# A change to a kernel

A Trainium2 kernel in Tile for eight cores. Each change is traced through the code before it is run; then its result is given, and at the end why.

## The inputs

From the reference program:

~~~python
kernel_name = 'mk_flamingo_gated_d1_seqx_r4_1dc17b'
~~~

The reference program's inputs, by name, type and shape, before any split over the cores:

~~~text
x: bfloat16 [4, 1024, 256]
ctx_1024: bfloat16 [4, 77, 256]
g_xattn: bfloat16 [1]
g_ffn: bfloat16 [1]
L0_xattn_Wq: bfloat16 [256, 256]
L0_xattn_bq: bfloat16 [256]
L0_xattn_Wk: bfloat16 [256, 256]
L0_xattn_bk: bfloat16 [256]
L0_xattn_Wv: bfloat16 [256, 256]
L0_xattn_bv: bfloat16 [256]
L0_xattn_Wo: bfloat16 [256, 256]
L0_xattn_bo: bfloat16 [256]
L0_ffn_w_router: bfloat16 [256, 8]
L0_ffn_w1: bfloat16 [8, 256, 1024]
L0_ffn_b1: bfloat16 [8, 1024]
L0_ffn_w2: bfloat16 [8, 1024, 256]
L0_ffn_b2: bfloat16 [8, 256]
~~~

## The kernel

This version passes the check below.

~~~python
import numpy as np
import ml_dtypes
from concourse import mybir, bass
from concourse.libnrt import PhysicalAddress, get_dma_mask_from_physical, logical_to_physical_core_id
F32 = mybir.dt.float32
BF = mybir.dt.bfloat16
I32 = mybir.dt.int32
U32 = mybir.dt.uint32
AF = mybir.ActivationFunctionType
ALU = mybir.AluOpType
AX = mybir.AxisListType
NG = 2
TT = 2
G = 256
CAP = 256
R = 5
def input_shard_spec():
    return {
        "x": (("core_a", "core_b"), "hbm", None),
        "ctx_1024": (("core_a", "core_b"), None, None),
    }
def _consts():
    ident = np.eye(128, dtype=np.float32)
    iota1 = np.tile(np.arange(1, 257, dtype=np.float32), (128, 1))
    tri = np.triu(np.ones((128, 128), np.float32), 1)
    ones = np.ones((128, 128), np.float32)
    mk = (np.arange(128)[:, None] // 16 == np.arange(8)[None, :]).astype(np.float32)
    r = np.arange(640)
    head = np.where(r < 616, r // 77, -1)
    mv = (head[:, None] == np.arange(128)[None, :] // 16).astype(np.float32)
    md = (head[:, None] == np.arange(8)[None, :]).astype(np.float32)
    mvo = np.concatenate([mv, md], 1).reshape(5, 128, 136).transpose(1, 0, 2).reshape(128, 680)
    i8 = np.tile(np.arange(8, dtype=np.float32), (128, 1))
    rest = np.concatenate([iota1, tri, ones, mvo, i8], 1)
    return np.concatenate([ident, mk], 1).astype(ml_dtypes.bfloat16), rest.astype(ml_dtypes.bfloat16)
def kernel(tc, ins, outs):
    nc = tc.nc
    V = nc.vector
    S = nc.scalar
    T = nc.tensor
    PL = nc.gpsimd
    out = outs[0]
    ET = mybir.EngineType
    id_np, rest_np = _consts()
    id_d = nc.inline_tensor(id_np, "k_ident")
    rest_d = nc.inline_tensor(rest_np, "k_rest")
    CW = rest_np.shape[1]
    with (
        tc.sbuf_pool(name="sb", bufs=1) as sb,
        tc.sbuf_pool(name="rot", bufs=2) as rot,
        tc.sbuf_pool(name="rot3", bufs=4) as rot3,
        tc.psum_pool(name="ps", bufs=1) as ps,
    ):
        banks = [ps.tile([128, 512], F32, name=f"bk{i}") for i in range(8)]
        use = {"list": list(range(8)), "i": 0}
        def phase(lst):
            use["list"], use["i"] = lst, 0
        def view(b, shape, dt):
            n = int(np.prod(shape[1:]))
            ap = banks[b][:] if dt == F32 else banks[b][:].bitcast(dt)
            ap = ap[:, 0:n]
            return ap.rearrange("p (a b) -> p a b", a=shape[1]) if len(shape) == 3 else ap
        def pb(shape, dt):
            b = use["list"][use["i"] % len(use["list"])]
            use["i"] += 1
            return view(b, shape, dt)
        zb = sb.tile([128, 512], BF, name="zb")
        V.memset(zb[:], 0.0)
        for _ in range(8):
            T.matmul(banks[7][:], lhsT=zb[:, 0:128], rhs=zb[:], start=True, stop=True)
        x_sb = sb.tile([128, 4, 256], BF, name="x_sb")
        xv = ins["x"][:, :, :].flatten().rearrange("(p t f) -> p t f", p=128, t=4)
        wnat = {}
        for nm in ("Wk", "Wq", "Wv", "Wo"):
            wnat[nm] = sb.tile([128, 2, 256], BF, name=f"{nm}_nat")
        def ldw(nm, eng):
            eng.dma_start(out=wnat[nm][:], in_=ins[f"L0_xattn_{nm}"][:, :].rearrange("(a p) f -> p a f", p=128))
        brow = sb.tile([8, 128], BF, name="brow")
        brow_src = {}
        def ldb(i, eng):
            nm = ("bq", "bk", "bv", "bo")[i]
            eng.dma_start(out=brow[2 * i : 2 * i + 2, :], in_=ins[f"L0_xattn_{nm}"][:].rearrange("(a p) -> a p", a=2))
        c1_sb = sb.tile([128, 136], BF, name="c1_sb")
        ctx_sb = sb.tile([77, 256], BF, name="ctx_sb")
        c_sb = sb.tile([128, CW], BF, name="c_sb")
        g_b = sb.tile([128, 2], BF, name="g_b")
        bo_b = sb.tile([128, 256], BF, name="bo_b")
        wr = sb.tile([128, 2, 8], BF, name="wr")
        nc.scalar.dma_start(out=c1_sb[:], in_=id_d[:, :])
        nc.sync.dma_start(out=x_sb[:, 0:2, :], in_=xv[:, 0:2, :])
        ldb(1, PL)
        nc.scalar.dma_start(out=ctx_sb[:], in_=ins["ctx_1024"][0, :, :])
        ldw("Wk", nc.sync)
        ldb(0, PL)
        ldw("Wq", nc.scalar)
        ldb(2, PL)
        ldb(3, PL)
        ldw("Wv", nc.sync)
        nc.scalar.dma_start(out=c_sb[:], in_=rest_d[:, :])
        nc.sync.dma_start(out=x_sb[:, 2:4, :], in_=xv[:, 2:4, :])
        PL.dma_start(out=g_b[:, 0:1], in_=ins["g_xattn"][:].partition_broadcast(128))
        PL.dma_start(out=g_b[:, 1:2], in_=ins["g_ffn"][:].partition_broadcast(128))
        ldw("Wo", nc.sync)
        nc.sync.dma_start(out=wr[:], in_=ins["L0_ffn_w_router"][:, :].rearrange("(a p) f -> p a f", p=128))
        nc.sync.dma_start(out=bo_b[:], in_=ins["L0_xattn_bo"][:].partition_broadcast(128))
        ident = c1_sb[:, 0:128]
        mk = c1_sb[:, 128:136]
        kblk = sb.tile([128, 2, 640], BF, name="kblk")
        ctxr = sb.tile([128, 2, 640], BF, name="ctxr")
        b1p = sb.tile([128, 1024], BF, name="b1p")
        b2p = sb.tile([128, 256], BF, name="b2p")
        PL.memset(ctxr[:, :, 616:640], 0.0)
        PL.memset(kblk[:, :, 616:640], 0.0)
        PL.memset(b1p[:], 0.0)
        PL.memset(b2p[:], 0.0)
        nc.sync.dma_start(out=b1p[0:8, :], in_=ins["L0_ffn_b1"][:, :])
        nc.sync.dma_start(out=b2p[0:8, :], in_=ins["L0_ffn_b2"][:, :])
        w1 = []
        w2 = []
        for e in range(8):
            a = sb.tile([128, 2, 1024], BF, name=f"w1_{e}")
            nc.sync.dma_start(out=a[:], in_=ins["L0_ffn_w1"][e, :, :].rearrange("(a p) f -> p a f", p=128))
            b = sb.tile([128, 8, 256], BF, name=f"w2_{e}")
            nc.sync.dma_start(out=b[:], in_=ins["L0_ffn_w2"][e, :, :].rearrange("(a p) f -> p a f", p=128))
            w1.append(a)
            w2.append(b)
        o = 0
        iota1 = c_sb[:, o : o + 256]; o += 256
        tri = c_sb[:, o : o + 128]; o += 128
        ones = c_sb[:, o : o + 128]; o += 128
        mvo = c_sb[:, o : o + 680].rearrange("p (r f) -> p r f", r=5); o += 680
        iota8 = c_sb[:, o : o + 8]; o += 8
        xg = [sb.tile([128, 2, CAP], BF, name=f"xg{i}") for i in range(2)]
        hT = [sb.tile([128, 8, CAP], BF, name=f"hT{i}") for i in range(2)]
        oT = [sb.tile([128, 2, CAP], BF, name=f"oT{i}") for i in range(2)]
        every = sb.tile([128, 8, 1024], BF, name="every")
        def fills():
            for tl in oT:
                PL.memset(tl[:], 0.0)
        wT = {nm: sb.tile([128, 2, 256], BF, name=f"{nm}T") for nm in ("Wk", "Wv", "Wq", "Wo")}
        def wtrans(nm):
            pt = pb([128, 2, 256], BF)
            for k in range(2):
                for a in range(2):
                    T.transpose(pt[:, k, a * 128 : (a + 1) * 128], wnat[nm][:, a, k * 128 : (k + 1) * 128], ident)
            S.copy(wT[nm][:], pt[:])
        x1 = sb.tile([128, 4, 256], F32, name="x1")
        xp = sb.tile([128, 4, 256], F32, name="xp")
        xn2b = sb.tile([128, 4, 256], BF, name="xn2b")
        P = sb.tile([128, 4, 8, CAP], BF, name="P")
        fin = sb.tile([128, 4, 256], BF, name="fin")
        cnt = sb.tile([1, NG, 16], I32, name="cnt")
        st = {}
        gf = sb.tile([128, 2], F32, name="gf")
        tgx = gf[:, 0:1]
        tgf = gf[:, 1:2]
        bf32 = sb.tile([128, 8], F32, name="bf32")
        bcol = sb.tile([128, 8], BF, name="bcol")
        vo = sb.tile([128, 2, R, 136], BF, name="vo")
        def prep_g():
            V.tensor_scalar(gf[:], g_b[:], 40.0, None, ALU.min)
            S.activation(gf[:], gf[:], AF.Exp, scale=2.0)
            V.tensor_scalar(gf[:], gf[:], 1.0, None, ALU.add)
            V.reciprocal(gf[:], gf[:])
            V.tensor_scalar(gf[:], gf[:], -2.0, 1.0, ALU.mult, ALU.add)
        mhalf = sb.tile([128, TT], F32, name="mhalf")
        V.memset(mhalf[:], -0.5)
        def rstd_pool(var, tag):
            y = rot.tile([128, TT], F32, name=f"y{tag}")
            V.tensor_scalar(y[:], var, 1e-5, None, ALU.add)
            PL.tensor_tensor(y[:], y[:], mhalf[:], ALU.pow)
            return y
        def prep_ctx():
            pt = pb([128, 2, 128], BF)
            for k in range(2):
                T.transpose(pt[:, k, 0:77], ctx_sb[:, k * 128 : (k + 1) * 128], ident[0:77, 0:77])
            for k in range(2):
                V.tensor_copy(
                    ctxr[:, k, 0:616].rearrange("p (h t) -> p h t", h=8),
                    pt[:, k, 0:77].unsqueeze(1).to_broadcast([128, 8, 77]),
                )
        def prep_bias():
            pt = pb([128, 8], BF)
            T.transpose(pt[:], brow[:], ident[0:8, 0:8])
            S.copy(bf32[:], pt[:])
            S.copy(bcol[:], pt[:])
        def prep_k():
            kps = pb([128, 2, 128], F32)
            for a in range(2):
                for k in range(2):
                    T.matmul(kps[:, a, 0:77], lhsT=wT["Wk"][:, k, a * 128 : (a + 1) * 128], rhs=ctxr[:, k, 0:77], start=(k == 0), stop=(k == 1))
            for a in range(2):
                V.scalar_tensor_tensor(
                    kblk[:, a, 0:616].rearrange("p (h t) -> p h t", h=8),
                    kps[:, a, 0:77].unsqueeze(1).to_broadcast([128, 8, 77]),
                    bf32[:, 2 + a : 3 + a],
                    mk.unsqueeze(2).to_broadcast([128, 8, 77]),
                    ALU.add, ALU.mult,
                )
        def prep_v(a):
            for r0, rn in ((0, 4), (4, 1)):
                vps = pb([128, 4, 128], F32)
                for r in range(r0, r0 + rn):
                    for k in range(2):
                        T.matmul(vps[:, r - r0, :], lhsT=ctxr[:, k, r * 128 : (r + 1) * 128], rhs=wT["Wv"][:, k, a * 128 : (a + 1) * 128], start=(k == 0), stop=(k == 1))
                V.tensor_tensor(vo[:, a, r0 : r0 + rn, 0:128], vps[:, 0:rn, :], mvo[:, r0 : r0 + rn, 0:128], ALU.mult)
        def prep_c():
            cps = pb([128, 256], F32)
            for k in range(2):
                T.matmul(cps[:], lhsT=bcol[:, 4 + k : 5 + k].to_broadcast([128, 128]), rhs=wT["Wo"][:, k, :], start=(k == 0), stop=(k == 1))
            crow = sb.tile([128, 256], F32, name="crow")
            V.tensor_tensor(crow[:], cps[:], bo_b[:], ALU.add)
            PL.tensor_scalar(crow[:], crow[:], tgx, None, ALU.mult)
            for t in range(4):
                PL.tensor_tensor(xp[:, t, :], crow[:], x_sb[:, t, :], ALU.add)
        worh = sb.tile([128, 2, 8], BF, name="worh")
        worl = sb.tile([128, 2, 8], BF, name="worl")
        swr = sb.tile([128, 8], F32, name="swr")
        cwr = sb.tile([128, 8], F32, name="cwr")
        def prep_r1():
            rps = pb([128, 4, 8], F32)
            for j in range(2):
                for k in range(2):
                    T.matmul(rps[:, j, :], lhsT=wnat["Wo"][:, k, j * 128 : (j + 1) * 128], rhs=wr[:, k, :], start=(k == 0), stop=(k == 1))
            worf = sb.tile([128, 2, 8], F32, name="worf")
            V.tensor_scalar(worf[:], rps[:, 0:2, :], tgx, None, ALU.mult)
            V.tensor_copy(worh[:], worf[:])
            V.tensor_tensor(worl[:], worf[:], worh[:], ALU.subtract)
        def prep_r2():
            rps2 = pb([128, 3, 8], F32)
            for k in range(2):
                T.matmul(rps2[:, 0, :], lhsT=ones, rhs=wr[:, k, :], start=(k == 0), stop=(k == 1))
            for k in range(2):
                T.matmul(rps2[:, 1, :], lhsT=bcol[:, 6 + k : 7 + k].to_broadcast([128, 128]), rhs=wr[:, k, :], start=(k == 0), stop=(k == 1))
            for k in range(2):
                for i, w in enumerate((worh, worl)):
                    T.matmul(rps2[:, 2, :], lhsT=bcol[:, 4 + k : 5 + k].to_broadcast([128, 128]), rhs=w[:, k, :], start=(k == 0 and i == 0), stop=(k == 1 and i == 1))
            cw0 = sb.tile([128, 8], F32, name="cw0")
            V.tensor_copy(swr[:], rps2[:, 0, :])
            V.tensor_copy(cw0[:], rps2[:, 1, :])
            V.scalar_tensor_tensor(cwr[:], cw0[:], tgx, rps2[:, 2, :], ALU.mult, ALU.add)
        def a_ln(g):
            t0 = g * TT
            stt = rot.tile([128, TT, 6], F32, name="st")
            mv = rot.tile([128, TT, 2], F32, name="mv")
            for t in range(TT):
                V.bn_stats(stt[:, t, :], x_sb[:, t0 + t, :])
                V.bn_aggr(mv[:, t, :], stt[:, t, :])
            rs = rstd_pool(mv[:, :, 1], "a")
            xn = rot.tile([128, TT, 256], BF, name="xn")
            for t in range(TT):
                V.tensor_scalar(xn[:, t, :], x_sb[:, t0 + t, :], mv[:, t, 0:1], rs[:, t : t + 1], ALU.subtract, ALU.mult)
            st["xn", g] = xn
        def a_q(g):
            xn = st["xn", g]
            xnT = rot.tile([128, 2, G], BF, name="xnT")
            pt = pb([128, 2, G], BF)
            for k in range(2):
                for t in range(TT):
                    T.transpose(pt[:, k, t * 128 : (t + 1) * 128], xn[:, t, k * 128 : (k + 1) * 128], ident)
            V.tensor_copy(xnT[:], pt[:])
            qT = rot.tile([128, 2, G], BF, name="qT")
            qps = pb([128, 2, G], F32)
            for a in range(2):
                for k in range(2):
                    T.matmul(qps[:, a, :], lhsT=wT["Wq"][:, k, a * 128 : (a + 1) * 128], rhs=xnT[:, k, :], start=(k == 0), stop=(k == 1))
            V.tensor_scalar(qT[:, 0, :], qps[:, 0, :], bf32[:, 0:1], None, ALU.add)
            S.activation(qT[:, 1, :], qps[:, 1, :], AF.Identity, bias=bf32[:, 1:2])
            st["qT", g] = qT
            st["E", g] = rot.tile([128, 10, G], BF, name="E")
        def a_s(g, j):
            qT = st["qT", g]
            E = st["E", g]
            sp = pb([128, 2, G], F32)
            for i in range(2):
                a, r = divmod(2 * j + i, 5)
                T.matmul(sp[:, i, :], lhsT=kblk[:, a, r * 128 : (r + 1) * 128], rhs=qT[:, a, :], start=True, stop=True)
            ab = rot.tile([128, 2, G], F32, name="ab")
            if j in (1, 3):
                S.activation(ab[:], sp[:], AF.Abs)
            else:
                V.tensor_scalar(ab[:].bitcast(I32), sp[:].bitcast(I32), 0x7FFFFFFF, None, ALU.bitwise_and)
            S.activation(E[:, 2 * j : 2 * j + 2, :], ab[:], AF.Exp, scale=0.25)
        def a_xT(g):
            t0 = g * TT
            xT = rot.tile([128, 2, G], BF, name="xT")
            pt = pb([128, 2, G], BF)
            for k in range(2):
                for t in range(TT):
                    T.transpose(pt[:, k, t * 128 : (t + 1) * 128], x_sb[:, t0 + t, k * 128 : (k + 1) * 128], ident)
            S.copy(xT[:], pt[:])
            st["xT", g] = xT
        def a_av(g):
            E = st["E", g]
            at = rot.tile([128, TT, 256], BF, name="at")
            for t in range(TT):
                av = pb([128, 2, 136], F32)
                for a in range(2):
                    for r in range(R):
                        T.matmul(av[:, a, :], lhsT=E[:, a * 5 + r, t * 128 : (t + 1) * 128], rhs=vo[:, a, r, :], start=(r == 0), stop=(r == 4))
                rd = rot.tile([128, 2, 8], F32, name="rd")
                V.reciprocal(rd[:], av[:, :, 128:136])
                V.tensor_tensor(
                    at[:, t, :].rearrange("p (a h d) -> p a h d", a=2, h=8),
                    av[:, :, 0:128].rearrange("p a (h d) -> p a h d", h=8),
                    rd[:].unsqueeze(3).to_broadcast([128, 2, 8, 16]),
                    ALU.mult,
                )
            st["at", g] = at
        def a_o(g):
            t0 = g * TT
            at = st["at", g]
            xT = st["xT", g]
            atT = rot.tile([128, 2, G], BF, name="atT")
            pt = pb([128, 2, G], BF)
            for k in range(2):
                for t in range(TT):
                    T.transpose(pt[:, k, t * 128 : (t + 1) * 128], at[:, t, k * 128 : (k + 1) * 128], ident)
            V.tensor_copy(atT[:], pt[:])
            op = pb([128, TT, 256], F32)
            for t in range(TT):
                for k in range(2):
                    T.matmul(op[:, t, :], lhsT=atT[:, k, t * 128 : (t + 1) * 128], rhs=wT["Wo"][:, k, :], start=(k == 0), stop=(k == 1))
            lp = pb([128, TT, 8], F32)
            for t in range(TT):
                ts = slice(t * 128, (t + 1) * 128)
                mm = [(xT, wr), (atT, worh), (atT, worl)]
                for i, (l_, r_) in enumerate(mm):
                    for k in range(2):
                        T.matmul(lp[:, t, :], lhsT=l_[:, k, ts], rhs=r_[:, k, :], start=(i == 0 and k == 0), stop=(i == 2 and k == 1))
            V.scalar_tensor_tensor(x1[:, t0 : t0 + TT, :], op[:], tgx, xp[:, t0 : t0 + TT, :], ALU.mult, ALU.add)
            u = rot.tile([128, TT, 8], F32, name="u")
            V.tensor_tensor(u[:], lp[:], cwr[:].unsqueeze(1).to_broadcast([128, TT, 8]), ALU.add)
            st["u", g] = u
        def a_ln2(g):
            t0 = g * TT
            st2 = rot.tile([128, TT, 6], F32, name="st2")
            mv2 = rot.tile([128, TT, 2], F32, name="mv2")
            for t in range(TT):
                V.bn_stats(st2[:, t, :], x1[:, t0 + t, :])
                V.bn_aggr(mv2[:, t, :], st2[:, t, :])
            rs2 = rstd_pool(mv2[:, :, 1], "b")
            nm2 = rot.tile([128, TT], F32, name="nm2")
            V.tensor_scalar(nm2[:], mv2[:, :, 0], -1.0, None, ALU.mult)
            st["rs2", g] = rs2
            st["nm2", g] = nm2
            st["mv2", g] = mv2
        def a_router1(g):
            t0 = g * TT
            u, nm2, rs2, mv2 = (st[k, g] for k in ("u", "nm2", "rs2", "mv2"))
            m8 = rot.tile([128, TT, 8], F32, name="m8")
            i8 = rot.tile([128, TT, 8], U32, name="i8")
            d = rot.tile([128, TT, 8], F32, name="d")
            for t in range(TT):
                V.scalar_tensor_tensor(u[:, t, :], swr[:], nm2[:, t : t + 1], u[:, t, :], ALU.mult, ALU.add)
                V.max(m8[:, t, :], u[:, t, :])
                V.max_index(i8[:, t, :], m8[:, t, :], u[:, t, :])
                V.tensor_scalar(d[:, t, :], u[:, t, :], m8[:, t, 0:1], rs2[:, t : t + 1], ALU.subtract, ALU.mult)
            ea = rot.tile([128, TT, 8], F32, name="ea")
            th = rot.tile([128, TT, 8], F32, name="th")
            S.activation(th[:], d[:], AF.Tanh, scale=0.5)
            ix = rot.tile([128, TT, 2], F32, name="ix")
            V.tensor_copy(ix[:], i8[:, :, 0:2])
            mask = rot.tile([128, TT, 8], BF, name="mask")
            m2 = rot.tile([128, TT, 8], BF, name="m2")
            for t in range(TT):
                V.tensor_scalar(m2[:, t, :], iota8, ix[:, t, 1:2], None, ALU.is_equal)
                V.scalar_tensor_tensor(mask[:, t, :], iota8, ix[:, t, 0:1], m2[:, t, :], ALU.is_equal, ALU.add)
            pp = pb([128, TT + 1, 8], F32)
            T.matmul(pp[:, 0, :], lhsT=tri, rhs=mask[:, 0, :], start=True, stop=True)
            T.matmul(pp[:, 1, :], lhsT=ones, rhs=mask[:, 0, :], start=True, stop=False)
            T.matmul(pp[:, 1, :], lhsT=tri, rhs=mask[:, 1, :], start=False, stop=True)
            T.matmul(pp[:, 2, :], lhsT=ones, rhs=mask[:, 0, :], start=True, stop=False)
            T.matmul(pp[:, 2, :], lhsT=ones, rhs=mask[:, 1, :], start=False, stop=True)
            V.tensor_scalar(xn2b[:, t0, :], x1[:, t0, :], mv2[:, 0, 0:1], rs2[:, 0:1], ALU.subtract, ALU.mult)
            V.tensor_scalar(xn2b[:, t0 + 1, :], x1[:, t0 + 1, :], mv2[:, 1, 0:1], rs2[:, 1:2], ALU.subtract, ALU.mult)
            pos = rot.tile([128, TT, 8], F32, name="pos")
            V.scalar_tensor_tensor(pos[:], pp[:, 0:TT, :], 1.0, mask[:], ALU.add, ALU.mult)
            V.tensor_scalar(cnt[0:1, g, 0:8], pp[0:1, TT, :], 1.0, None, ALU.max)
            V.tensor_scalar(cnt[0:1, g, 8:16], pp[0:1, TT, :], 128.0, None, ALU.max)
            st["pos", g] = pos
            eb = rot.tile([128, TT, 8], F32, name="eb")
            V.tensor_scalar(eb[:], th[:], -1.0, 1.0, ALU.mult, ALU.add)
            V.reciprocal(eb[:], eb[:])
            V.scalar_tensor_tensor(ea[:], th[:], 1.0, eb[:], ALU.add, ALU.mult)
            sm = rot.tile([128, TT], F32, name="sm")
            V.tensor_reduce(sm[:], ea[:], AX.X, ALU.add)
            V.reciprocal(sm[:], sm[:])
            V.tensor_scalar(sm[:], sm[:], tgf, None, ALU.mult)
            gate = rot.tile([128, TT, 8], BF, name="gate")
            for t in range(TT):
                V.scalar_tensor_tensor(gate[:, t, :], ea[:, t, :], sm[:, t : t + 1], mask[:, t, :], ALU.mult, ALU.mult)
            st["gate", g] = gate
        vsr = [V.shape_register(e) for e in range(16)]
        def shapes_v(g):
            why = "counts are clamped to >= 128 and sum a 0/1 mask over 256 tokens"
            _, vs = nc.values_load_multi_w_load_instructions(cnt[0:1, g, 8:16], engines=(ET.DVE,), min_val=128, max_val=CAP, skip_runtime_bounds_check_because=why)
            for q in range(2):
                V.move_shape(vsr[8 * g + 4 * q : 8 * g + 4 * q + 4], [[(1, vs[4 * q + i]), (1, 1), (1, 1), (1, 1)] for i in range(4)])
        def a_P(g, e):
            t0 = g * TT
            vr = vsr[8 * g + e]
            for t in range(TT):
                if 8 * g + e < 3:
                    V.tensor_scalar(P[:, t0 + t, e, :], iota1, st["pos", g][:, t, e : e + 1], None, ALU.is_equal)
                    continue
                V.tensor_scalar(P[:, t0 + t, e, :].shape_from_register(vr), iota1.shape_from_register(vr), st["pos", g][:, t, e : e + 1], None, ALU.is_equal)
        xps = view(5, [128, 2, CAP], F32)
        ops = view(6, [128, 2, CAP], F32)
        yps = view(7, [128, TT, 256], F32)
        hb = {"i": 0}
        psr = [T.shape_register(e) for e in range(16)]
        zsr = [T.shape_register(16 + e) for e in range(16)]
        asr = [S.shape_register(e) for e in range(16)]
        def shapes(g):
            why = "counts are clamped to >= 1 and sum a 0/1 mask over 256 tokens"
            _, vs = nc.values_load_multi_w_load_instructions(cnt[0:1, g, 0:8], engines=(ET.PE, ET.Activation), min_val=1, max_val=CAP, skip_runtime_bounds_check_because=why)
            for q in range(2):
                T.move_shape(psr[8 * g + 4 * q : 8 * g + 4 * q + 4], [[(1, vs[4 * q + i]), (1, 1), (1, 1), (1, 1)] for i in range(4)])
                T.move_shape(zsr[8 * g + 4 * q : 8 * g + 4 * q + 4], [[(0, vs[4 * q + i]), (1, 1), (1, 1), (1, 1)] for i in range(4)])
                S.move_shape(asr[8 * g + 4 * q : 8 * g + 4 * q + 4], [[(1, vs[4 * q + i]), (CAP, 2), (1, 1), (1, 1)] for i in range(4)])
        def m_gather(i):
            g, e = divmod(i, 8)
            t0 = g * TT
            pr, ar = psr[i], asr[i]
            for k in range(2):
                for t in range(TT):
                    T.matmul(xps[:, k, :].shape_from_register(pr), lhsT=xn2b[:, t0 + t, k * 128 : (k + 1) * 128], rhs=P[:, t0 + t, e, :].shape_from_register(pr), start=(t == 0), stop=(t == TT - 1))
            S.activation(xg[i % 2][:].shape_from_register(ar), xps[:].shape_from_register(ar), AF.Identity)
        def m_w1(i):
            g, e = divmod(i, 8)
            b = i % 2
            pr, ar = psr[i], asr[i]
            for m2_ in range(4):
                hl = (3, 4) if i < 4 else (3, 4, 0)
                hp = view(hl[hb["i"] % len(hl)], [128, 2, CAP], F32)
                hb["i"] += 1
                for mi in range(2):
                    m = m2_ * 2 + mi
                    T.matmul(hp[:, mi, :].shape_from_register(pr), lhsT=b1p[:, m * 128 : (m + 1) * 128], rhs=ident[:, e : e + 1].to_broadcast([128, CAP]).shape_from_register(zsr[i]), start=True, stop=False)
                    for k in range(2):
                        T.matmul(hp[:, mi, :].shape_from_register(pr), lhsT=w1[e][:, k, m * 128 : (m + 1) * 128], rhs=xg[b][:, k, :].shape_from_register(pr), start=False, stop=(k == 1))
                S.activation(hT[b][:, 2 * m2_ : 2 * m2_ + 2, :].shape_from_register(ar), hp[:].shape_from_register(ar), AF.Gelu_apprx_tanh)
        def m_w2(i):
            g, e = divmod(i, 8)
            b = i % 2
            pr, ar = psr[i], asr[i]
            for f in range(2):
                T.matmul(ops[:, f, :].shape_from_register(pr), lhsT=b2p[:, f * 128 : (f + 1) * 128], rhs=ident[:, e : e + 1].to_broadcast([128, CAP]).shape_from_register(zsr[i]), start=True, stop=False)
                for m in range(8):
                    T.matmul(ops[:, f, :].shape_from_register(pr), lhsT=w2[e][:, m, f * 128 : (f + 1) * 128], rhs=hT[b][:, m, :].shape_from_register(pr), start=False, stop=(m == 7))
            S.activation(oT[b][:].shape_from_register(ar), ops[:].shape_from_register(ar), AF.Identity)
        def m_S(i):
            g, e = divmod(i, 8)
            t0 = g * TT
            sps = view(2, [128, 512], F32)
            sv = sps[:, 0:128].bitcast(BF)
            for t in range(TT):
                T.transpose(sv[:, t * 128 : (t + 1) * 128], P[:, t0 + t, e, 0:128], ident)
            for t in range(TT):
                T.matmul(sps[:, 128:129], lhsT=P[:, t0 + t, e, 0:128], rhs=st["gate", g][:, t, e : e + 1], start=(t == 0), stop=(t == TT - 1))
            Sm = rot3.tile([128, 256], BF, name="Sm")
            gs = rot3.tile([128, 1], F32, name="gs")
            V.tensor_copy(Sm[:], sv)
            V.tensor_copy(gs[:], sps[:, 128:129])
            st["S", i] = Sm
            st["gs", i] = gs
        def m_oT(i):
            ots = (view(2, [128, 512], F32)[:, 256:384] if i < 3 else view(1, [128, 512], F32)[:, 0:128]).bitcast(BF)
            for f in range(2):
                T.transpose(ots[:, f * 128 : (f + 1) * 128], oT[i % 2][:, f, 0:128], ident)
            O = rot.tile([128, 256], BF, name="O")
            V.tensor_scalar(O[:], ots[:], st["gs", i][:], None, ALU.mult)
            st["O", i] = O
        def m_scatter(i):
            e = i % 8
            if e == 0:
                T.matmul(yps[:].rearrange("p a b -> p (a b)"), lhsT=ident, rhs=zb[:], start=True, stop=False, skip_group_check=True)
            for t in range(TT):
                T.matmul(yps[:, t, :], lhsT=st["S", i][:, t * 128 : (t + 1) * 128], rhs=st["O", i][:], start=False, stop=(e == 7), skip_group_check=True)
        def m_fin(g):
            t0 = g * TT
            V.tensor_tensor(fin[:, t0 : t0 + TT, :], yps[:], x1[:, t0 : t0 + TT, :], ALU.add)
        prep_ctx()
        a_ln(0)
        prep_bias()
        wtrans("Wk")
        wtrans("Wq")
        prep_k()
        a_q(0)
        for j in range(5):
            a_s(0, j)
        prep_g()
        wtrans("Wv")
        for a in range(2):
            PL.tensor_copy(vo[:, a, :, 128:136], mvo[:, :, 128:136])
        prep_v(0)
        prep_v(1)
        wtrans("Wo")
        a_xT(0)
        prep_c()
        prep_r1()
        prep_r2()
        a_av(0)
        a_ln(1)
        fills()
        phase([0, 1])
        a_q(1)
        for j in range(5):
            a_s(1, j)
        gl = sb.tile([128, 1], BF, name="gl")
        S.activation(gl[:], st["E", 1][:, 9, 0:1], AF.Gelu_apprx_tanh)
        phase([3, 4, 5, 6, 7])
        a_o(0)
        a_ln2(0)
        a_router1(0)
        phase([0, 1])
        PL.memset(every[:, :, :], 0.0)
        for e in range(3):
            a_P(0, e)
        shapes_v(0)
        a_xT(1)
        a_av(1)
        a_o(1)
        a_ln2(1)
        a_router1(1)
        ov = out[:, :, :].flatten().rearrange("(r p f) -> p r f", r=8, p=128)
        recvs = []
        with tc.collective(replica_groups=[list(range(8))], shared_outs=[every[:]], sems=2) as cc:
            def send(g):
                cols = slice(g * 512, g * 512 + 512)
                for arm in tc.SwitchCoreId([ET.Pool], n=256):
                    rank = arm.logical % 8
                    root = logical_to_physical_core_id(arm.logical - rank, arm.node_id_4 & 1, trn_type="TRN2")
                    pa = PhysicalAddress.from_phys(root)
                    if rank == 0:
                        cc.wait_entry_barrier(synchronizes=[every[:, :, cols]])
                        cc.wait_inc(cc.sems[g], sum(recv_counts(arm)), acquire=[every[:, :, cols]])
                    else:
                        cc.remote_dma(
                            every[:, rank, cols], fin[:, 2 * g : 2 * g + 2, :].rearrange("p t f -> p (t f)"),
                            remote_sem=cc.sems[g], pid=pa.pnc, routing_id=pa.rid,
                            dma_engine_mask=get_dma_mask_from_physical(arm.pa.phys, root),
                        )
            def recv_counts(arm):
                base = arm.logical - arm.logical % 8
                ph = [logical_to_physical_core_id(base + r, arm.node_id_4 & 1, trn_type="TRN2") for r in range(8)]
                return [bin(get_dma_mask_from_physical(p, ph[0])).count("1") for p in ph[1:]]
            def store(g):
                cols = slice(g * 512, g * 512 + 512)
                nc.sync.dma_start(out=ov[:, 1:8, cols], in_=every[:, 1:8, cols])
                nc.sync.dma_start(out=ov[:, 0, cols], in_=fin[:, 2 * g : 2 * g + 2, :].rearrange("p t f -> p (t f)"))
            N = 8 * NG
            ms = tc.manual_schedule(engines={ET.PE, ET.Activation, ET.DVE})
            ms.__enter__()
            shapes(0)
            m_gather(0)
            for i in range(N + 2):
                if i < N:
                    m_w1(i)
                    if i + 3 < N:
                        if i + 3 == 8:
                            shapes_v(1)
                        a_P((i + 3) // 8, (i + 3) % 8)
                    m_S(i)
                if i + 1 < N:
                    if (i + 1) % 8 == 0:
                        shapes((i + 1) // 8)
                    m_gather(i + 1)
                if i > 1:
                    m_oT(i - 2)
                if 0 < i <= N:
                    m_w2(i - 1)
                if i > 1:
                    m_scatter(i - 2)
                    if (i - 2) % 8 == 7:
                        m_fin((i - 2) // 8)
                        send((i - 2) // 8)
            ms.__exit__(None, None, None)
            for g in range(NG):
                store(g)
~~~

## The check

Each version is built for the chip and then run in the instruction-level simulator with its race detector on. The run must end, and the outputs must be finite and agree with the reference within bounds. A version can fail by a data race, a semaphore race, a deadlock, NaN or inf, wrong values, a read of memory that it has not written, or a refusal by the build. The simulator fills memory that was never written with NaN and refuses most reads of bytes that still belong to an earlier tile. Tile gives a tile its slot at its first write; tiles of one tag take their slots in the order in which the code first writes them, while other ready work may be reordered; a deadlock over slots is found when the kernel is built. The race detector takes semaphore waits and drains, with what follows from them, as order. Queue order serves between TensorE's matmuls and transposes, except in the row-tile case below; on another engine it does not order a compute instruction's write after an earlier compute instruction's read, whatever the distance. It also counts as data races, when nothing orders them, two engines on one PSUM bank and 32-partition quadrant, reads included; two matmuls from different row tiles of one tiling mode into one bank and quadrant; and two Pool instructions in which different Q7 cores both read or both write the same 16 partitions, the cores being counted from each operand's start partition. A wait on an engine's compute instruction covers its earlier compute instructions. Most reads of SBUF or PSUM bytes last written under another tensor's name are refused, padding included.

## Change 1, to the kernel above

~~~diff
--- before.py
+++ after.py
@@ -50,6 +50,7 @@
         tc.sbuf_pool(name="rot", bufs=2) as rot,
         tc.sbuf_pool(name="rot3", bufs=4) as rot3,
         tc.psum_pool(name="ps", bufs=1) as ps,
+        tc.manual_schedule(engines={ET.PE, ET.Activation, ET.DVE}),
     ):
         banks = [ps.tile([128, 512], F32, name=f"bk{i}") for i in range(8)]
         use = {"list": list(range(8)), "i": 0}
@@ -66,6 +67,8 @@
             return view(b, shape, dt)
         zb = sb.tile([128, 512], BF, name="zb")
         V.memset(zb[:], 0.0)
+        mhalf = sb.tile([128, TT], F32, name="mhalf")
+        V.memset(mhalf[:], -0.5)
         for _ in range(8):
             T.matmul(banks[7][:], lhsT=zb[:, 0:128], rhs=zb[:], start=True, stop=True)
         x_sb = sb.tile([128, 4, 256], BF, name="x_sb")
@@ -157,14 +160,13 @@
         bf32 = sb.tile([128, 8], F32, name="bf32")
         bcol = sb.tile([128, 8], BF, name="bcol")
         vo = sb.tile([128, 2, R, 136], BF, name="vo")
-        def prep_g():
+        def prep_g1():
             V.tensor_scalar(gf[:], g_b[:], 40.0, None, ALU.min)
             S.activation(gf[:], gf[:], AF.Exp, scale=2.0)
+        def prep_g2():
             V.tensor_scalar(gf[:], gf[:], 1.0, None, ALU.add)
             V.reciprocal(gf[:], gf[:])
             V.tensor_scalar(gf[:], gf[:], -2.0, 1.0, ALU.mult, ALU.add)
-        mhalf = sb.tile([128, TT], F32, name="mhalf")
-        V.memset(mhalf[:], -0.5)
         def rstd_pool(var, tag):
             y = rot.tile([128, TT], F32, name=f"y{tag}")
             V.tensor_scalar(y[:], var, 1e-5, None, ALU.add)
@@ -189,21 +191,25 @@
             for a in range(2):
                 for k in range(2):
                     T.matmul(kps[:, a, 0:77], lhsT=wT["Wk"][:, k, a * 128 : (a + 1) * 128], rhs=ctxr[:, k, 0:77], start=(k == 0), stop=(k == 1))
-            for a in range(2):
-                V.scalar_tensor_tensor(
-                    kblk[:, a, 0:616].rearrange("p (h t) -> p h t", h=8),
-                    kps[:, a, 0:77].unsqueeze(1).to_broadcast([128, 8, 77]),
-                    bf32[:, 2 + a : 3 + a],
-                    mk.unsqueeze(2).to_broadcast([128, 8, 77]),
-                    ALU.add, ALU.mult,
-                )
-        def prep_v(a):
-            for r0, rn in ((0, 4), (4, 1)):
+            st["kps"] = kps
+        def prep_kb(a):
+            V.scalar_tensor_tensor(
+                kblk[:, a, 0:616].rearrange("p (h t) -> p h t", h=8),
+                st["kps"][:, a, 0:77].unsqueeze(1).to_broadcast([128, 8, 77]),
+                bf32[:, 2 + a : 3 + a],
+                mk.unsqueeze(2).to_broadcast([128, 8, 77]),
+                ALU.add, ALU.mult,
+            )
+        def prep_v_mm(a):
+            for p, (r0, rn) in enumerate(((0, 4), (4, 1))):
                 vps = pb([128, 4, 128], F32)
                 for r in range(r0, r0 + rn):
                     for k in range(2):
                         T.matmul(vps[:, r - r0, :], lhsT=ctxr[:, k, r * 128 : (r + 1) * 128], rhs=wT["Wv"][:, k, a * 128 : (a + 1) * 128], start=(k == 0), stop=(k == 1))
-                V.tensor_tensor(vo[:, a, r0 : r0 + rn, 0:128], vps[:, 0:rn, :], mvo[:, r0 : r0 + rn, 0:128], ALU.mult)
+                st["vps", a, p] = vps
+        def prep_v_ev(a):
+            for p, (r0, rn) in enumerate(((0, 4), (4, 1))):
+                V.tensor_tensor(vo[:, a, r0 : r0 + rn, 0:128], st["vps", a, p][:, 0:rn, :], mvo[:, r0 : r0 + rn, 0:128], ALU.mult)
         def prep_c():
             cps = pb([128, 256], F32)
             for k in range(2):
@@ -245,42 +251,57 @@
             mv = rot.tile([128, TT, 2], F32, name="mv")
             for t in range(TT):
                 V.bn_stats(stt[:, t, :], x_sb[:, t0 + t, :])
+            for t in range(TT):
                 V.bn_aggr(mv[:, t, :], stt[:, t, :])
-            rs = rstd_pool(mv[:, :, 1], "a")
+            st["mv", g] = mv
+            st["rs", g] = rstd_pool(mv[:, :, 1], "a")
+        def a_xn(g):
+            t0 = g * TT
+            mv, rs = st["mv", g], st["rs", g]
             xn = rot.tile([128, TT, 256], BF, name="xn")
             for t in range(TT):
                 V.tensor_scalar(xn[:, t, :], x_sb[:, t0 + t, :], mv[:, t, 0:1], rs[:, t : t + 1], ALU.subtract, ALU.mult)
             st["xn", g] = xn
-        def a_q(g):
+        def a_xnT(g):
             xn = st["xn", g]
             xnT = rot.tile([128, 2, G], BF, name="xnT")
             pt = pb([128, 2, G], BF)
-            for k in range(2):
-                for t in range(TT):
+            for t in range(TT):
+                for k in range(2):
                     T.transpose(pt[:, k, t * 128 : (t + 1) * 128], xn[:, t, k * 128 : (k + 1) * 128], ident)
-            V.tensor_copy(xnT[:], pt[:])
-            qT = rot.tile([128, 2, G], BF, name="qT")
+            (V.tensor_copy if g == 0 else S.copy)(xnT[:], pt[:])
+            st["xnT", g] = xnT
+        def a_q(g):
+            xnT = st["xnT", g]
             qps = pb([128, 2, G], F32)
             for a in range(2):
                 for k in range(2):
                     T.matmul(qps[:, a, :], lhsT=wT["Wq"][:, k, a * 128 : (a + 1) * 128], rhs=xnT[:, k, :], start=(k == 0), stop=(k == 1))
-            V.tensor_scalar(qT[:, 0, :], qps[:, 0, :], bf32[:, 0:1], None, ALU.add)
-            S.activation(qT[:, 1, :], qps[:, 1, :], AF.Identity, bias=bf32[:, 1:2])
-            st["qT", g] = qT
+            st["qps", g] = qps
+            st["qT", g] = rot.tile([128, 2, G], BF, name="qT")
             st["E", g] = rot.tile([128, 10, G], BF, name="E")
+        def a_qe(g, a, eng):
+            if eng is V:
+                V.tensor_scalar(st["qT", g][:, a, :], st["qps", g][:, a, :], bf32[:, a : a + 1], None, ALU.add)
+            else:
+                S.activation(st["qT", g][:, a, :], st["qps", g][:, a, :], AF.Identity, bias=bf32[:, a : a + 1])
         def a_s(g, j):
             qT = st["qT", g]
-            E = st["E", g]
             sp = pb([128, 2, G], F32)
             for i in range(2):
                 a, r = divmod(2 * j + i, 5)
                 T.matmul(sp[:, i, :], lhsT=kblk[:, a, r * 128 : (r + 1) * 128], rhs=qT[:, a, :], start=True, stop=True)
-            ab = rot.tile([128, 2, G], F32, name="ab")
-            if j in (1, 3):
+            st["sp", g, j] = sp
+        def a_abs(g, j, eng):
+            ab = rot3.tile([128, 2, G], F32, name="ab")
+            sp = st["sp", g, j]
+            if eng is S:
                 S.activation(ab[:], sp[:], AF.Abs)
             else:
                 V.tensor_scalar(ab[:].bitcast(I32), sp[:].bitcast(I32), 0x7FFFFFFF, None, ALU.bitwise_and)
-            S.activation(E[:, 2 * j : 2 * j + 2, :], ab[:], AF.Exp, scale=0.25)
+            st["ab", g, j] = ab
+        def a_exp(g, j):
+            S.activation(st["E", g][:, 2 * j : 2 * j + 2, :], st["ab", g, j][:], AF.Exp, scale=0.25)
         def a_xT(g):
             t0 = g * TT
             xT = rot.tile([128, 2, G], BF, name="xT")
@@ -290,37 +311,41 @@
                     T.transpose(pt[:, k, t * 128 : (t + 1) * 128], x_sb[:, t0 + t, k * 128 : (k + 1) * 128], ident)
             S.copy(xT[:], pt[:])
             st["xT", g] = xT
-        def a_av(g):
+        def a_av(g, t):
             E = st["E", g]
-            at = rot.tile([128, TT, 256], BF, name="at")
-            for t in range(TT):
-                av = pb([128, 2, 136], F32)
-                for a in range(2):
-                    for r in range(R):
-                        T.matmul(av[:, a, :], lhsT=E[:, a * 5 + r, t * 128 : (t + 1) * 128], rhs=vo[:, a, r, :], start=(r == 0), stop=(r == 4))
-                rd = rot.tile([128, 2, 8], F32, name="rd")
-                V.reciprocal(rd[:], av[:, :, 128:136])
-                V.tensor_tensor(
-                    at[:, t, :].rearrange("p (a h d) -> p a h d", a=2, h=8),
-                    av[:, :, 0:128].rearrange("p a (h d) -> p a h d", h=8),
-                    rd[:].unsqueeze(3).to_broadcast([128, 2, 8, 16]),
-                    ALU.mult,
-                )
-            st["at", g] = at
-        def a_o(g):
-            t0 = g * TT
+            av = pb([128, 2, 136], F32)
+            for a in range(2):
+                for r in range(R):
+                    T.matmul(av[:, a, :], lhsT=E[:, a * 5 + r, t * 128 : (t + 1) * 128], rhs=vo[:, a, r, :], start=(r == 0), stop=(r == 4))
+            st["av", g, t] = av
+            if t == 0:
+                st["at", g] = rot.tile([128, TT, 256], BF, name="at")
+        def a_norm(g, t):
+            av = st["av", g, t]
+            rd = rot.tile([128, 2, 8], F32, name="rd")
+            V.reciprocal(rd[:], av[:, :, 128:136])
+            V.tensor_tensor(
+                st["at", g][:, t, :].rearrange("p (a h d) -> p a h d", a=2, h=8),
+                av[:, :, 0:128].rearrange("p a (h d) -> p a h d", h=8),
+                rd[:].unsqueeze(3).to_broadcast([128, 2, 8, 16]),
+                ALU.mult,
+            )
+        def a_atT(g, eng):
             at = st["at", g]
-            xT = st["xT", g]
             atT = rot.tile([128, 2, G], BF, name="atT")
             pt = pb([128, 2, G], BF)
-            for k in range(2):
-                for t in range(TT):
+            for t in range(TT):
+                for k in range(2):
                     T.transpose(pt[:, k, t * 128 : (t + 1) * 128], at[:, t, k * 128 : (k + 1) * 128], ident)
-            V.tensor_copy(atT[:], pt[:])
+            (V.tensor_copy if eng is V else S.copy)(atT[:], pt[:])
+            st["atT", g] = atT
+        def a_o(g):
+            xT, atT = st["xT", g], st["atT", g]
             op = pb([128, TT, 256], F32)
             for t in range(TT):
                 for k in range(2):
                     T.matmul(op[:, t, :], lhsT=atT[:, k, t * 128 : (t + 1) * 128], rhs=wT["Wo"][:, k, :], start=(k == 0), stop=(k == 1))
+            st["op", g] = op
             lp = pb([128, TT, 8], F32)
             for t in range(TT):
                 ts = slice(t * 128, (t + 1) * 128)
@@ -328,9 +353,13 @@
                 for i, (l_, r_) in enumerate(mm):
                     for k in range(2):
                         T.matmul(lp[:, t, :], lhsT=l_[:, k, ts], rhs=r_[:, k, :], start=(i == 0 and k == 0), stop=(i == 2 and k == 1))
-            V.scalar_tensor_tensor(x1[:, t0 : t0 + TT, :], op[:], tgx, xp[:, t0 : t0 + TT, :], ALU.mult, ALU.add)
+            st["lp", g] = lp
+        def a_x1(g):
+            t0 = g * TT
+            V.scalar_tensor_tensor(x1[:, t0 : t0 + TT, :], st["op", g][:], tgx, xp[:, t0 : t0 + TT, :], ALU.mult, ALU.add)
+        def a_u(g):
             u = rot.tile([128, TT, 8], F32, name="u")
-            V.tensor_tensor(u[:], lp[:], cwr[:].unsqueeze(1).to_broadcast([128, TT, 8]), ALU.add)
+            V.tensor_tensor(u[:], st["lp", g][:], cwr[:].unsqueeze(1).to_broadcast([128, TT, 8]), ALU.add)
             st["u", g] = u
         def a_ln2(g):
             t0 = g * TT
@@ -338,47 +367,63 @@
             mv2 = rot.tile([128, TT, 2], F32, name="mv2")
             for t in range(TT):
                 V.bn_stats(st2[:, t, :], x1[:, t0 + t, :])
+            for t in range(TT):
                 V.bn_aggr(mv2[:, t, :], st2[:, t, :])
-            rs2 = rstd_pool(mv2[:, :, 1], "b")
+            st["mv2", g] = mv2
+            st["rs2", g] = rstd_pool(mv2[:, :, 1], "b")
             nm2 = rot.tile([128, TT], F32, name="nm2")
             V.tensor_scalar(nm2[:], mv2[:, :, 0], -1.0, None, ALU.mult)
-            st["rs2", g] = rs2
             st["nm2", g] = nm2
-            st["mv2", g] = mv2
-        def a_router1(g):
-            t0 = g * TT
-            u, nm2, rs2, mv2 = (st[k, g] for k in ("u", "nm2", "rs2", "mv2"))
+        def a_top2(g):
+            u, nm2 = st["u", g], st["nm2", g]
             m8 = rot.tile([128, TT, 8], F32, name="m8")
             i8 = rot.tile([128, TT, 8], U32, name="i8")
+            for t in range(TT):
+                V.scalar_tensor_tensor(u[:, t, :], swr[:], nm2[:, t : t + 1], u[:, t, :], ALU.mult, ALU.add)
+            for t in range(TT):
+                V.max(m8[:, t, :], u[:, t, :])
+            for t in range(TT):
+                V.max_index(i8[:, t, :], m8[:, t, :], u[:, t, :])
+            mask = rot.tile([128, TT, 8], BF, name="mask")
+            m1 = rot.tile([128, TT, 8], BF, name="m1")
+            m2 = rot.tile([128, TT, 8], BF, name="m2")
+            io = iota8.unsqueeze(1).to_broadcast([128, TT, 8])
+            V.tensor_tensor(m1[:], io, i8[:, :, 0:1].to_broadcast([128, TT, 8]), ALU.is_equal)
+            V.tensor_tensor(m2[:], io, i8[:, :, 1:2].to_broadcast([128, TT, 8]), ALU.is_equal)
+            V.tensor_tensor(mask[:], m1[:], m2[:], ALU.add)
+            st["m8", g] = m8
+            st["mask", g] = mask
+        def a_pos_mm(g):
+            mask = st["mask", g]
+            pp = pb([128, TT + 1, 8], F32)
+            T.matmul(pp[:, 2, :], lhsT=ones, rhs=mask[:, 0, :], start=True, stop=False)
+            T.matmul(pp[:, 2, :], lhsT=ones, rhs=mask[:, 1, :], start=False, stop=True)
+            T.matmul(pp[:, 1, :], lhsT=ones, rhs=mask[:, 0, :], start=True, stop=False)
+            T.matmul(pp[:, 1, :], lhsT=tri, rhs=mask[:, 1, :], start=False, stop=True)
+            T.matmul(pp[:, 0, :], lhsT=tri, rhs=mask[:, 0, :], start=True, stop=True)
+            st["pp", g] = pp
+        def a_xn2(g):
+            t0 = g * TT
+            mv2, rs2 = st["mv2", g], st["rs2", g]
+            for t in range(TT):
+                V.tensor_scalar(xn2b[:, t0 + t, :], x1[:, t0 + t, :], mv2[:, t, 0:1], rs2[:, t : t + 1], ALU.subtract, ALU.mult)
+        def a_pos(g):
+            pp = st["pp", g]
+            V.tensor_scalar(cnt[0:1, g, 0:8], pp[0:1, TT, :], 1.0, None, ALU.max)
+            V.tensor_scalar(cnt[0:1, g, 8:16], pp[0:1, TT, :], 128.0, None, ALU.max)
+            pos = rot.tile([128, TT, 8], F32, name="pos")
+            V.scalar_tensor_tensor(pos[:], pp[:, 0:TT, :], 1.0, st["mask", g][:], ALU.add, ALU.mult)
+            st["pos", g] = pos
+        def a_d(g):
             d = rot.tile([128, TT, 8], F32, name="d")
             for t in range(TT):
-                V.scalar_tensor_tensor(u[:, t, :], swr[:], nm2[:, t : t + 1], u[:, t, :], ALU.mult, ALU.add)
-                V.max(m8[:, t, :], u[:, t, :])
-                V.max_index(i8[:, t, :], m8[:, t, :], u[:, t, :])
-                V.tensor_scalar(d[:, t, :], u[:, t, :], m8[:, t, 0:1], rs2[:, t : t + 1], ALU.subtract, ALU.mult)
-            ea = rot.tile([128, TT, 8], F32, name="ea")
+                V.tensor_scalar(d[:, t, :], st["u", g][:, t, :], st["m8", g][:, t, 0:1], st["rs2", g][:, t : t + 1], ALU.subtract, ALU.mult)
             th = rot.tile([128, TT, 8], F32, name="th")
             S.activation(th[:], d[:], AF.Tanh, scale=0.5)
-            ix = rot.tile([128, TT, 2], F32, name="ix")
-            V.tensor_copy(ix[:], i8[:, :, 0:2])
-            mask = rot.tile([128, TT, 8], BF, name="mask")
-            m2 = rot.tile([128, TT, 8], BF, name="m2")
-            for t in range(TT):
-                V.tensor_scalar(m2[:, t, :], iota8, ix[:, t, 1:2], None, ALU.is_equal)
-                V.scalar_tensor_tensor(mask[:, t, :], iota8, ix[:, t, 0:1], m2[:, t, :], ALU.is_equal, ALU.add)
-            pp = pb([128, TT + 1, 8], F32)
-            T.matmul(pp[:, 0, :], lhsT=tri, rhs=mask[:, 0, :], start=True, stop=True)
-            T.matmul(pp[:, 1, :], lhsT=ones, rhs=mask[:, 0, :], start=True, stop=False)
-            T.matmul(pp[:, 1, :], lhsT=tri, rhs=mask[:, 1, :], start=False, stop=True)
-            T.matmul(pp[:, 2, :], lhsT=ones, rhs=mask[:, 0, :], start=True, stop=False)
-            T.matmul(pp[:, 2, :], lhsT=ones, rhs=mask[:, 1, :], start=False, stop=True)
-            V.tensor_scalar(xn2b[:, t0, :], x1[:, t0, :], mv2[:, 0, 0:1], rs2[:, 0:1], ALU.subtract, ALU.mult)
-            V.tensor_scalar(xn2b[:, t0 + 1, :], x1[:, t0 + 1, :], mv2[:, 1, 0:1], rs2[:, 1:2], ALU.subtract, ALU.mult)
-            pos = rot.tile([128, TT, 8], F32, name="pos")
-            V.scalar_tensor_tensor(pos[:], pp[:, 0:TT, :], 1.0, mask[:], ALU.add, ALU.mult)
-            V.tensor_scalar(cnt[0:1, g, 0:8], pp[0:1, TT, :], 1.0, None, ALU.max)
-            V.tensor_scalar(cnt[0:1, g, 8:16], pp[0:1, TT, :], 128.0, None, ALU.max)
-            st["pos", g] = pos
+            st["th", g] = th
+        def a_gate(g):
+            th = st["th", g]
+            ea = rot.tile([128, TT, 8], F32, name="ea")
             eb = rot.tile([128, TT, 8], F32, name="eb")
             V.tensor_scalar(eb[:], th[:], -1.0, 1.0, ALU.mult, ALU.add)
             V.reciprocal(eb[:], eb[:])
@@ -389,7 +434,7 @@
             V.tensor_scalar(sm[:], sm[:], tgf, None, ALU.mult)
             gate = rot.tile([128, TT, 8], BF, name="gate")
             for t in range(TT):
-                V.scalar_tensor_tensor(gate[:, t, :], ea[:, t, :], sm[:, t : t + 1], mask[:, t, :], ALU.mult, ALU.mult)
+                V.scalar_tensor_tensor(gate[:, t, :], ea[:, t, :], sm[:, t : t + 1], st["mask", g][:, t, :], ALU.mult, ALU.mult)
             st["gate", g] = gate
         vsr = [V.shape_register(e) for e in range(16)]
         def shapes_v(g):
@@ -481,49 +526,99 @@
         def m_fin(g):
             t0 = g * TT
             V.tensor_tensor(fin[:, t0 : t0 + TT, :], yps[:], x1[:, t0 : t0 + TT, :], ALU.add)
+        a_ln(0)
         prep_ctx()
-        a_ln(0)
         prep_bias()
         wtrans("Wk")
         wtrans("Wq")
+        prep_g1()
+        a_xn(0)
         prep_k()
+        prep_kb(0)
+        a_xnT(0)
+        a_ln(1)
         a_q(0)
-        for j in range(5):
-            a_s(0, j)
-        prep_g()
+        a_qe(0, 0, V)
+        a_qe(0, 1, S)
+        prep_kb(1)
+        a_s(0, 0)
+        a_s(0, 1)
         wtrans("Wv")
+        a_abs(0, 0, S)
+        a_exp(0, 0)
+        a_abs(0, 1, V)
+        a_s(0, 2)
+        a_s(0, 3)
+        a_exp(0, 1)
+        a_abs(0, 2, V)
+        a_s(0, 4)
+        prep_v_mm(0)
+        a_abs(0, 3, V)
+        a_exp(0, 2)
+        prep_v_ev(0)
+        a_xn(1)
+        a_exp(0, 3)
+        a_abs(0, 4, S)
+        prep_v_mm(1)
+        prep_v_ev(1)
+        a_exp(0, 4)
+        a_xnT(1)
+        wtrans("Wo")
+        a_q(1)
+        a_av(0, 0)
+        prep_g2()
+        a_norm(0, 0)
+        a_av(0, 1)
+        a_qe(1, 1, S)
+        a_norm(0, 1)
+        a_qe(1, 0, V)
+        prep_c()
+        prep_r1()
+        a_xT(0)
+        phase([0, 1])
+        a_s(1, 0)
+        a_abs(1, 0, S)
+        a_s(1, 1)
+        phase([3, 4, 5, 6, 7])
+        a_atT(0, V)
+        a_exp(1, 0)
+        prep_r2()
+        a_o(0)
+        a_abs(1, 1, S)
+        a_x1(0)
+        a_u(0)
+        a_exp(1, 1)
+        phase([0, 1])
+        a_s(1, 2)
+        a_ln2(0)
+        a_abs(1, 2, S)
+        a_s(1, 3)
+        a_exp(1, 2)
+        a_top2(0)
+        phase([3, 4, 5, 6, 7])
+        a_pos_mm(0)
+        a_abs(1, 3, V)
+        a_xn2(0)
+        a_exp(1, 3)
+        phase([0, 1])
+        a_s(1, 4)
+        a_pos(0)
+        a_P(0, 0)
+        a_d(0)
+        a_abs(1, 4, S)
+        a_exp(1, 4)
+        a_P(0, 1)
+        a_gate(0)
+        gl = sb.tile([128, 1], BF, name="gl")
+        S.activation(gl[:], st["E", 1][:, 9, 0:1], AF.Gelu_apprx_tanh)
+        a_xT(1)
+        a_P(0, 2)
+        shapes_v(0)
         for a in range(2):
             PL.tensor_copy(vo[:, a, :, 128:136], mvo[:, :, 128:136])
-        prep_v(0)
-        prep_v(1)
-        wtrans("Wo")
-        a_xT(0)
-        prep_c()
-        prep_r1()
-        prep_r2()
-        a_av(0)
-        a_ln(1)
         fills()
-        phase([0, 1])
-        a_q(1)
-        for j in range(5):
-            a_s(1, j)
-        gl = sb.tile([128, 1], BF, name="gl")
-        S.activation(gl[:], st["E", 1][:, 9, 0:1], AF.Gelu_apprx_tanh)
-        phase([3, 4, 5, 6, 7])
-        a_o(0)
-        a_ln2(0)
-        a_router1(0)
-        phase([0, 1])
-        PL.memset(every[:, :, :], 0.0)
-        for e in range(3):
-            a_P(0, e)
-        shapes_v(0)
-        a_xT(1)
-        a_av(1)
-        a_o(1)
-        a_ln2(1)
-        a_router1(1)
+        for r in range(8):
+            PL.memset(every[:, r, :], 0.0)
         ov = out[:, :, :].flatten().rearrange("(r p f) -> p r f", r=8, p=128)
         recvs = []
         with tc.collective(replica_groups=[list(range(8))], shared_outs=[every[:]], sems=2) as cc:
@@ -551,8 +646,6 @@
                 nc.sync.dma_start(out=ov[:, 1:8, cols], in_=every[:, 1:8, cols])
                 nc.sync.dma_start(out=ov[:, 0, cols], in_=fin[:, 2 * g : 2 * g + 2, :].rearrange("p t f -> p (t f)"))
             N = 8 * NG
-            ms = tc.manual_schedule(engines={ET.PE, ET.Activation, ET.DVE})
-            ms.__enter__()
             shapes(0)
             m_gather(0)
             for i in range(N + 2):
@@ -563,6 +656,25 @@
                             shapes_v(1)
                         a_P((i + 3) // 8, (i + 3) % 8)
                     m_S(i)
+                    if i == 0:
+                        a_av(1, 0)
+                        a_av(1, 1)
+                        a_norm(1, 0)
+                        a_norm(1, 1)
+                    if i == 1:
+                        a_atT(1, V)
+                        a_o(1)
+                        a_x1(1)
+                        a_u(1)
+                        a_ln2(1)
+                    if i == 2:
+                        a_top2(1)
+                        a_pos_mm(1)
+                        a_xn2(1)
+                        a_pos(1)
+                        a_d(1)
+                    if i == 3:
+                        a_gate(1)
                 if i + 1 < N:
                     if (i + 1) % 8 == 0:
                         shapes((i + 1) // 8)
@@ -576,6 +688,5 @@
                     if (i - 2) % 8 == 7:
                         m_fin((i - 2) // 8)
                         send((i - 2) // 8)
-            ms.__exit__(None, None, None)
             for g in range(NG):
                 store(g)
~~~

### Trace

1. Hunks in order.
 - The manual schedule for PE, Activation and DVE now covers the whole body.
 - `mhalf` and its memset move to the top.
 - `prep_g` is split into `prep_g1` and `prep_g2`, both on `gf`.
 - `prep_k` leaves `kps` in `st`, and `prep_kb(a)` reads it later. `prep_v` is split into `prep_v_mm` and `prep_v_ev`.
 - `a_ln`, `a_xn`, `a_xnT`, `a_q`, `a_qe`, `a_s`, `a_abs` and `a_exp` are split out. `ab` moves to `rot3`, 4 slots.
 - `a_av`, `a_norm`, `a_atT`, `a_o`, `a_x1` and `a_u` are split, with PSUM views held in `st`.
 - The router is split into `a_top2`, `a_pos_mm`, `a_xn2`, `a_pos`, `a_d` and `a_gate`. `ix` goes away and `m1` is new.
 - The prologue call order is rewritten. The `PL.tensor_copy(vo[:, a, :, 128:136], ...)` loop and `fills()` now follow `shapes_v(0)`, and the `every` memset is cut into eight.
 - Group 1's second half moves into loop trips 0 to 3, and the old manual-schedule enter and exit go.

2. `mhalf`: `V.memset(mhalf[:], -0.5)` stands before any `rstd_pool` call, so `PL.tensor_tensor(y[:], y[:], mhalf[:], ALU.pow)` finds it written. `prep_g1` writes `gf` before `prep_g2`; the first users of `tgx`, `prep_c` and `prep_r1`, come after `prep_g2`. This closes.

3. Is any held PSUM view overwritten by a later `pb` before it is read? With eight banks from 0:
 - ctx 0, bias 1, Wk 2, Wq 3, `kps` 4, `xnT(0)` 5, `qps(0)` 6, sp00 7, sp01 0, Wv 1, sp02 2, sp03 3, sp04 4.
 - `prep_kb(1)` is called before `a_s(0, 4)`, so `kps` is spent when bank 4 is rewritten.
 - `prep_v_mm(0)` takes 5 and 6 after both `a_qe(0, *)`. `prep_v_mm(1)` takes 7 and 0 after `a_abs(0, 0)` and `a_abs(0, 1)`.
 - `xnT(1)` 1, Wo 2, `qps(1)` 3, av00 4 (after `a_abs(0, 4, S)`), av01 5, `prep_c` 6, `prep_r1` 7, `xT(0)` 0.

 Every earlier content has been read by a line above its successor.

4. The same question for the phased part.
 - Banks [0, 1]: sp10 on 0, sp11 on 1.
 - Banks from 3: atT(0) on 3 after both `a_qe(1, *)`, r2 on 4 after `a_norm(0, 0)`, op on 5 after `a_norm(0, 1)`, lp on 6.
 - sp12 on 0 after `a_abs(1, 0, S)`; sp13 on 1 after `a_abs(1, 1, S)`.
 - `a_pos_mm(0)` on 3; sp14 on 0 after `a_abs(1, 2, S)`; xT(1) on 1 after `a_abs(1, 3, V)`.
 - Trip 0: av10 on 0, av11 on 1. Trip 1: atT(1) on 0, op on 1, lp on 0. Trip 2: pp on 1.

 `m_w1` uses (3, 4) while `i < 4`, and `m_oT` reaches bank 1 only from `m_oT(3)`, at trip 5. No view is clobbered.

5. Could slots deadlock under program order? `ab` has four slots; the fifth, `a_abs(0, 4)`, needs the slot of ab00, whose `a_exp(0, 0)` is earlier. In group 1, the later `ab` tiles reuse slots whose `a_exp` calls also precede them. `rd` has two slots: the third use, `a_norm(1, 0)`, follows both uses in group 0. `E`, `qT`, `at`, `xnT`, `pos` and `mask` have one tile per group, two slots each. No release waits on a later line.

6. Order in the loop: `a_P(1, 0)` comes at trip 5 and reads `pos` from `a_pos(1)` at trip 2; `shapes_v(1)` at trip 5 follows the `cnt` write. `m_S(8)` reads `gate` from trip 3. `m_gather(8)` comes at trip 7 and reads `xn2b` from trip 2. All producers lead.

7. Operand legality in `a_top2`: `V.tensor_tensor(m1[:], io, i8[:, :, 0:1].to_broadcast(...), ALU.is_equal)` takes two SBUF streams, bf16 and uint32. The Trainium skill's VectorE page says integer operands are converted to fp32, exact below 2^24, and indices here are 0 to 7. All operands start at partition 0. This closes.

8. Who writes `vo` before its first read? `prep_v_ev(a)` writes `vo[:, a, r0 : r0 + rn, 0:128]`: with (0, 4) and (4, 1), columns 0 to 127 of all five blocks. The only writer of columns 128 to 135 is `PL.tensor_copy(vo[:, a, :, 128:136], mvo[:, :, 128:136])`. Before the change it stood before `prep_v(0)` and so before `a_av(0)`. It now stands after `shapes_v(0)`.

9. The first reader is `a_av(0, 0)`, called right after `a_q(1)`: `T.matmul(av[:, a, :], ..., rhs=vo[:, a, r, :], ...)`. Its `rhs` is the full 136 columns, 128 to 135 included. At a = 0, r = 0 the read covers 8 columns that no earlier line has written. `a_av(0, 1)` does the same.

10. Could the Pool copy still run first, since Pool is not in the manual set? Tile draws dependencies from the order of the code: a read followed by a write of the same bytes is a write-after-read edge, which makes the copy wait for `a_av(0, *)`. Free reordering of Pool cannot cross that edge, and no memset fills `vo`. The matmul reads unwritten SBUF on every schedule.

11. What follows from that read: columns 128 to 135 are the softmax denominators, and `V.reciprocal(rd[:], av[:, :, 128:136])` would carry the NaN fill into `at`, `x1` and the output. The read of unwritten bytes itself comes first.

12. The `every` memset in eight pieces still covers all `[8, 1024]` before the collective, and `fills()` still zeroes `oT` before `m_w2` uses it.

13. Weighing: banks, slots and router order hold. The moved `vo` copy leaves `a_av(0, 0)` reading never-written columns, certain on any schedule and met in the first group's attention. The forecast is a refused read of unwritten memory; reporting as NaN is the lesser alternative.

Verdict before the run: it reads memory that it has not written, or goes out of bounds (chance of passing: 3 in 100).

### Result

The version read memory that it had not written, or went out of bounds.

~~~text
concourse.bass_interp.WorkerFailure: Worker process crashed during simulation: 1 (exit code 1), 2 (exit code 1), 3 (exit code 1), 4 (exit code 1), 5 (exit code 1), 6 (exit code 1), 7 (exit code 1), 8 (exit code 1)
Worker 1 raised RuntimeError: Attempt to read data for sbuf tensor vo_219 (id: 60) accessed memory that's partially uninitialized
(The other workers' errors are in this exception's `raised`, and on stderr.)
~~~

## Trying a fix

Steps 8 to 10 found this fault: the message's partially uninitialized `vo_219` is `vo`, whose columns 128 to 135 the Pool copy writes too late. The copy must precede `a_av(0, 0)` in the code; its old place behind `wtrans("Wv")` supplies that.

~~~diff
--- before.py
+++ after.py
@@ -545,4 +545,6 @@
         a_s(0, 1)
         wtrans("Wv")
+        for a in range(2):
+            PL.tensor_copy(vo[:, a, :, 128:136], mvo[:, :, 128:136])
         a_abs(0, 0, S)
         a_exp(0, 0)
@@ -615,6 +617,4 @@
         a_P(0, 2)
         shapes_v(0)
-        for a in range(2):
-            PL.tensor_copy(vo[:, a, :, 128:136], mvo[:, :, 128:136])
         fills()
         for r in range(8):
~~~

The two copies fill columns 128 to 135 of all five blocks for both halves, and `prep_v_ev` fills the rest, so each `a_av` matmul now depends on written bytes only. The copies need just the constants DMA, so no cycle arises, and no tile or slot is added. The remaining risk is a second fault further on, in the split router or in the group 1 work inside the loop, which the early stop hid. Chance of passing: 84 in 100.

The patched version passed the check.

The run confirms that the check finds no unwritten read and no second fault in the split router or the loop; the patched version was not run on a chip. The patch cures the fault: it adds only the order that the `a_av` reads need, and every other move of the change stays. Any place ahead of `a_av(0, 0)` and after the lines that load `c_sb` and define `mvo` and `vo` would serve as well.

## Why change 1 failed

The deciding rule, a refused read of unwritten bytes, is the checker's statement; that a later write in the code cannot serve an earlier read is Tile's, which takes dependencies from the order in which the code traces accesses. Before the change the copy stood ahead of `prep_v(0)` and so of `a_av(0)`.

A chip would be harmed too by the failing code's own order: group 0's denominators would be products with leftover SBUF bytes, giving wrong attention unless those bytes happened to hold the pattern (not run).

The trace in hindsight. The forecast was right. Steps 8 to 10 decided it.

Step 2 holds when recounted: `prep_c` and `prep_r1` do follow `prep_g2`. The bank walk of step 3 recounts to the same banks, 0 through 7 and round again to `xT(0)` on 0, as does step 4's.

The patched version, which differs from the failing one only in the copy's place, bears out the closed doubts on banks, slots, `mhalf` and `m1` under the check.

To carry over. When a change moves a block that fills part of a tile, list the column ranges each writer covers and find the first read that touches the moved writer's range; that writer must still precede the read in the code's order, unless another writer fills the range first with values that serve the read.
